# A change to a kernel

A Trainium2 kernel in raw Bass. Each change is traced through the code before it is run; then its result is given, and at the end why.

## The inputs

From the reference program:

~~~python
kernel_name = 'mk_recurrent_d2_jaxref_r8_048c99'
~~~

The reference program's inputs, by name, type and shape:

~~~text
L0_attn_x: float32 [8, 256, 256]
L0_attn_Wq: float32 [256, 256]
L0_attn_bq: float32 [256]
L0_attn_Wk: float32 [256, 256]
L0_attn_bk: float32 [256]
L0_attn_Wv: float32 [256, 256]
L0_attn_bv: float32 [256]
L0_attn_Wo: float32 [256, 256]
L0_attn_bo: float32 [256]
L0_ffn_router_weight: float32 [8, 256]
L0_ffn_gate_up_proj: float32 [8, 352, 256]
L0_ffn_down_proj: float32 [8, 256, 176]
L0_ffn_sh_gate_w: float32 [704, 256]
L0_ffn_sh_up_w: float32 [704, 256]
L0_ffn_sh_down_w: float32 [256, 704]
L0_ffn_shared_gate_w: float32 [1, 256]
L1_attn_w_qkv: float32 [256, 768]
L1_attn_b_qkv: float32 [768]
L1_attn_w_proj: float32 [256, 256]
L1_attn_b_proj: float32 [256]
L1_ffn_gate_w: float32 [16, 256]
L1_ffn_w1: bfloat16 [16, 176, 256]
L1_ffn_w2: bfloat16 [16, 256, 176]
L1_ffn_w3: bfloat16 [16, 176, 256]
L1_ffn_sw1: bfloat16 [352, 256]
L1_ffn_sw2: bfloat16 [256, 352]
L1_ffn_sw3: bfloat16 [352, 256]
~~~

## The kernel

This version passes the check below. Parts that the changes do not touch are left out, as marked.

~~~python
from contextlib import ExitStack
import concourse.bass as bass
from concourse import mybir
F32 = mybir.dt.float32
F32R = mybir.dt.float32r
BF16 = mybir.dt.bfloat16
F16 = mybir.dt.float16
U32 = mybir.dt.uint32
ALU = mybir.AluOpType
ACT = mybir.ActivationFunctionType
AX = mybir.AxisListType
ds = bass.ds
# ... lines 13 to 39 left out
NSEQ = 8
# ... lines 41 to 85 left out
def two_block_kernel(nc, x_in, cf_in, cb_in, a0_in, c0_in, r0_in, w0_in, a1_in, c1_in, r1_in, w1_in, spread_in, out):
    NCH = x_in.shape[0] // CH
    NTOK = x_in.shape[0] // P
# ... lines 89 to 102 left out
    with ExitStack() as ctx:
# ... lines 104 to 289 left out
        slots_set, owners_set, scattered = sem("slots_set"), sem("owners_set"), both("rows_scattered")
# ... lines 291 to 362 left out
        def _(sp):
# ... lines 364 to 389 left out
            def first_slots(L):
                sp.wait_ge(scattered[L], 16 * 2 * NTOK)
# ... lines 392 to 514 left out
                store_parts(i, 0)
                store_parts(i, 1)
                load_sequence(2 * i)
                load_gate_up(i - 2)
            load_sequence(NSEQ - 1)
            w1_rows = w1_in.rearrange("n p c -> (n p) c")[0:ROWS[1], :].rearrange("(e i) c -> i e c", i=INNER)
            sp.wait_ge(st_ps, after(12 * (NSEQ - 2)))
            for n in range(4):
                e = slice(4 * n, 4 * n + 4)
                sp.dma_start(dn_stage[:, n, :, 0:D], w1_rows[0:P, e, 2 * KT * P:WCOLS]).then_inc(s_stage, 16)
                for rows in (REST, REST_LOW):
                    sp.dma_start(dn_stage[rows, n, :, D:2 * D], w1_rows[P:INNER, e, 2 * KT * P:WCOLS])\
                      .then_inc(s_stage, 16)
            first_slots(1)
            expert_rows(1)
            for n in range(YRING):
                sp.wait_ge(returned[n], 16 * len(range(n, SLOTS[1], YRING)))
            for c in range(NCH):
                for r in range(2):
                    row = r * NTOK * P + c * CH
                    sp.dma_start(rets1[:, TPC * c:TPC * c + TPC, r, :],
                                 returned_dram[row:row + CH, :].rearrange("(t p) d -> p t d", p=P))\
                      .then_inc(back_landed[c], 16)
            ov = out.rearrange("(n t p) d -> n p t d", p=P, t=2)
            for n in range(NTOK // 2):
                sp.wait_ge(x_done, half(1, n + 1))
                sp.dma_start(ov[n], x[:, 2 * n:2 * n + 2, :]).then_inc(s_out, 16)
            sp.wait_ge(s_out, 16 * NTOK // 2)
        @block.gpsimd
        def _(pool):
            pool.memset(zrow[:], 0.0).then_inc(s_zrow, 1)
            pool.memset(unused_labels[:], 0.0).then_inc(s_zrow, 1)
            pool.wait_ge(s_zrow, 2)
            pool.iota(unused_labels[:, :, 0].bitcast(U32), [[P, YRING]], base=UNUSED, channel_multiplier=1)\
                .then_inc(s_zrow, 1)
            pool.memset(labels, 0.0).then_inc(labels_set, 1)
            pool.memset(mneg[:], 0.0).then_inc(s_zero, 1)
            pool.memset(vo[:, :, :, P:VO], 1.0).then_inc(ones_set, 1)
            pool.memset(ones_t[:], 1.0).then_inc(consts_set, 1)
            pool.wait_ge(consts_set, 1)
            pool.affine_select(before_t[:], ones_t[:], [[1, P]], ALU.is_gt, 0.0, base=0, channel_multiplier=-1)\
                .then_inc(consts_set, 1)
            pool.memset(onesf[:], 1.0)
            pool.iota(counting[:], [[1, SMAX + 1]], base=0, channel_multiplier=0,
                      allow_small_or_imprecise_dtypes=True).then_inc(consts_set, 1)
            own_keys, later_keys = mT[0:BLOCK_ROWS - ALL_ROWS, :], mT[32:32 + BLOCK_ROWS - ALL_ROWS, :]
            pool.wait_ge(consts_set, 3)
            pool.memset(own_keys, 1.0).then_inc(rows_set, 1)
            pool.memset(later_keys, 0.0).then_inc(rows_set, 1)
            pool.wait_ge(rows_set, 1)
            pool.affine_select(own_keys, own_keys, [[1, SEQ]], ALU.is_ge, 0.0, base=0, channel_multiplier=-32)\
                .then_inc(rows_set, 1)
            pool.wait_ge(rows_set, 2)
            pool.affine_select(later_keys, later_keys, [[1, SEQ]], ALU.is_ge, -1e30, base=0, channel_multiplier=-32)\
                .then_inc(rows_set, 1)
            pool.wait_ge(rows_set, 4)
            pool.affine_select(own_keys, own_keys, [[-1, SEQ]], ALU.is_ge, 0.0, base=31, channel_multiplier=32)\
                .then_inc(rows_set, 1)
            def scatter_row(L, t, r):
                at = slot_of[:, r * NTOK + t:r * NTOK + t + 1]
                pool.indirect_dma_start(out=slots_dram[L], out_offset=bass.IndirectOffsetOnAxis(ap=at, axis=0),
                                        in_=(xn, xn_rows)[L][:, t, :], in_offset=None).then_inc(scattered[L], 16)
            def scatter(together):
                pool.wait_ge(slots_set, 1)
                pool.wait_ge(s_xn, NTOK)
                for n in range(2 * NTOK):
                    if n and n % together == 0:
                        pool.wait_ge(scattered[0], 16 * n)
                    scatter_row(0, n // 2, n % 2)
            def labels_of(r):
                if r:
                    pool.wait_ge(scattered[1], 16 * NTOK)
                else:
                    pool.wait_ge(slots_set, 2)
                    pool.wait_ge(s_xn, token(1, NTOK))
                    pool.wait_ge(s_zeroed[1], 32 * SLOTS[1])
                pool.wait_ge(labels_set, 2 * r + 1)
                pool.iota(labels[:, :, 0].bitcast(U32), [[P, NTOK]], base=r * NTOK * P,
                          channel_multiplier=1).then_inc(labels_set, 1)
                pool.wait_ge(labels_set, 2 * r + 2)
# ... lines 595 to 603 stand in the diff
            def zero_later_keys(bb, g):
                for part, (done, exps, queries_) in enumerate(((2, exps0, slice(0, P)), (3, exps1, slice(0, P)))):
                    pool.wait_ge(exd, after(12 * bb + 3 * g + done))
                    own = exps[:, g % 2, :, queries_]
                    pool.affine_select(own, own, [[0, 4], [1, P]], ALU.is_ge, 0.0, base=0, channel_multiplier=-1)\
                        .then_inc(exps_masked, 1)
            def low_part(j):
                pool.wait_ge(part_mid, after(j + 1))
                pool.wait_ge(part_low, after(j))
                if j == 6:
                    pool.wait_ge(x_done, 2 * NCH)
                if j == 4:
                    for t in range(NTOK - RETS, NTOK):
                        pool.wait_ge(rets_landed[t % RETS], 2 * landings(0, t, RETS, NTOK))
                pool.tensor_tensor(part_of(j, 2), by_sequence(rest_of(j)), part_of(j, 1), ALU.subtract)\
                    .then_inc(part_low, 1)
            def attention(u):
                for g in range(4):
# ... lines 622 to 630 stand in the diff
                    pool.wait_ge(ys_stored[n], 16 * len(range(n, SLOTS[0], YRING)))
                for t in range(NTOK):
                    if t >= RETS:
                        pool.wait_ge(combined, t - RETS + 1)
                    if t and t % paced == 0:
                        pool.wait_ge(rets_landed[(t - 1) % RETS], 2 * landings(0, t - 1, RETS, NTOK))
                    for r in range(2):
                        at = slot_of[:, r * NTOK + t:r * NTOK + t + 1]
                        pool.indirect_dma_start(out=rets[0][:, t % RETS, r, :], out_offset=None, in_=results_dram,
                                                in_offset=bass.IndirectOffsetOnAxis(ap=at, axis=0))\
                            .then_inc(rets_landed[t % RETS], 16)
            pool.wait_ge(s_xn, NTOK)
            pool.memset(dnh0.bitcast(F32)[:, :, 1, :], 0.0).then_inc(s_zero, 1)
            pool.memset(dnl0.bitcast(F32)[:, :, 1, :], 0.0).then_inc(s_zero, 1)
            pool.wait_ge(s_zeroed[0], 16)
            scatter(8)
            pool.wait_ge(scattered[0], 16 * 2 * NTOK)
            pool.wait_ge(s_ps[0], 2 * NCH)
            pool.memset(hs0[:, :, INNER:D], 0.0).then_inc(pads_set, 1)
            pool.wait_ge(pads_set, 1)
            pool.wait_ge(biases_and_slopes_landed, 112)
            pool.memset(position_row[SLOPE_ROW:ALL_ROWS], 1.0).then_inc(rows_set, 1)
            pool.wait_ge(rows_set, 6)
            pool.tensor_copy(position_row[SLOPE_ROW:MAX_ROW], key_pos[SLOPE_ROW:MAX_ROW]).then_inc(rows_set, 1)
            pool.wait_ge(rows_set, 7)
            pool.wait_ge(slopes_set, 1)
            for a in range(2):
                ins = pool.tensor_copy(slope_row[SLOPE_ROW:MAX_ROW].rearrange("p (t r a) n -> p a t r n", r=2, a=2)[:, a],
                                       slopes[SLOPE_ROW:MAX_ROW, 5, :].rearrange("p (r a t) -> p a t r", r=2, a=2)[:, a]
                                       .unsqueeze(3).to_broadcast([3, H // 4, 2, 64]))
            ins.then_inc(rows_set, 1)
            pool.wait_ge(rows_set, 8)
            pool.wait_ge(s_a1, 16 * (4 + HD))
            for n in range(8):
                if n:
                    pool.wait_ge(columns_set, 2 * n)
                columns = a1[:, n * P:(n + 1) * P]
                pool.tensor_copy(by_head, columns).then_inc(columns_set, 1)
                pool.wait_ge(columns_set, 2 * n + 1)
                pool.tensor_copy(columns.rearrange("p (d h) -> p d h", d=HD),
                                 by_head.rearrange("p (h d) -> p d h", d=HD)).then_inc(columns_set, 1)
            pool.wait_ge(columns_set, 16)
            gather(4)
            pool.wait_ge(s_down, SHARED[0] * NCH)
            pool.memset(v1[:, :, :, HD:2 * HD], 1.0).then_inc(ones_set, 1)
            pool.wait_ge(ones_set, 2)
            low_part(4)
            low_part(5)
            for u in range(NSEQ):
                attention(u)
            pool.wait_ge(s_ps[1], after(NSEQ))
            pool.memset(hs1[:, :, INNER:D], 0.0).then_inc(pads_set, 1)
            for j in range(SLOTS[1]):
                pool.wait_ge(ey_sb, tile(1, j + 1))
                pool.indirect_dma_start(out=returned_dram,
                                        out_offset=bass.IndirectOffsetOnAxis(ap=return_rows[:, j % XRING, :], axis=0),
                                        in_=ys1[:, j % YRING, :], in_offset=None).then_inc(returned[j % YRING], 16)
        @block.tensor
        def _(pe):
            prime(pe, [s_ps[1], proj_ps, v_ps, sm_ps, mt_ps, st_ps, pv_ps, on_ps, at_ps])
            pe.wait_ge(s_cf, 16)
            def out_projection(L, bank, a, t0, w, acol):
                for t in range(2):
                    for m in range(2):
                        mm = pe.matmul(PS[bank][:, t * D:(t + 1) * D], a[:, m, (t0 + t) * P:(t0 + t + 1) * P],
                                       w[:, acol + m * D:acol + (m + 1) * D], start=(m == 0 and t == 0),
                                       stop=(m == 1), skip_group_check=True)
                mm.then_inc(s_ps[L], 1)
            def front(L, c, halves=range(KT)):
                banks = (6, 7) if L == 0 and c % 2 == 0 or L and c < 2 else (4, 5)
                if L and c == NCH - 1:
                    banks = (TAIL_BANK, TAIL_BANK)
                if 0 in halves and (L or c):
                    pe.wait_ge(s_xn, token(L, TPC * c + TPC))
                if L and c == 1:
                    pe.wait_ge(lg_read, c)
                    pe.wait_ge(part_rest, after(4))
                    pe.wait_ge(vbias_ready, 1)
                if L and c == 2:
                    pe.wait_ge(s_res, 2 * NCH)
# ... lines 711 to 713 left out
                for k in halves:
                    if L and c == NCH - 1 and k:
                        pe.wait_ge(xt_sb, half(1, 2 * c + 1))
                    elif L and c:
                        pe.wait_ge(xt_sb, half(L, 2 * c - 2 + k + 1))
                    elif c >= 2:
# ... lines 720 to 759 left out
            def keys_values(i, t):
                if t < 2:
                    if i == 0:
                        pe.wait_ge(xt_sb, 2 * NCH)
                    elif t == 0:
# ... lines 765 to 767 left out
                elif i:
                    pe.wait_ge(kv_sb, 4 * i + t - 1)
                elif t == 2:
# ... lines 771 to 860 left out
            def shared_down_high(L, k):
# ... lines 862 to 864 left out
                elif n == 0 and c >= 1 + L:
# ... lines 866 to 1002 left out
            def scores(bb, p):
# ... lines 1004 to 1013 left out
                elif p == 1:
# ... lines 1015 to 1126 left out
            def attention(u):
                ahead, done = u + 1 < NSEQ, u >= 1
# ... lines 1129 to 1183 left out
                if ahead:
                    max_transposes(u + 1)
                    if held:
                        outputs(u - 1)
                        if u + 2 < NSEQ:
# ... lines 1189 to 1197 left out
            for u in range(NSEQ):
# ... lines 1199 to 1201 left out
            pe.wait_ge(s_sb[1], after(NSEQ - 1))
            heads_transposes(NSEQ - 1, 0)
            heads_transposes(NSEQ - 1, 1)
            outputs_transposes(NSEQ - 1)
            outputs(NSEQ - 1)
            pe.wait_ge(s_sb[1], after(NSEQ))
# ... lines 1208 to 1218 left out
            shared_gates(1, SHARED[1])
            pe.wait_ge(ey_sb, tile(1, SLOTS[1]))
            shared(1, (1, 2, 3), nothing, begun=True)
        @block.scalar
        def _(act):
            prime(act, [part_high, part_mid, v_sb, exd, ot_sb, at_sb])
            act.wait_ge(s_cf, 16)
            eps_ln = cf[:, C_EPS:C_EPS + 1]
            def deviation(L, c):
                act.wait_ge(s_mv, chunk(L, c + 1))
                tiles = slice(TPC * c, TPC * c + TPC)
                act.activation(sd[:, tiles], mv[:, tiles, 1], ACT.Sqrt, bias=eps_ln).then_inc(s_sd, 1)
            def x_copies(L, c, halves=range(KT)):
                banks = (6, 7) if L == 0 and c % 2 == 0 or L and c < 2 else (4, 5)
                if L and c == NCH - 1:
                    banks = (TAIL_BANK, TAIL_BANK)
                for k in halves:
                    act.wait_ge(xt_ps, half(L, 2 * c + k + 1))
                    act.activation(xt[:, k, c * CH:(c + 1) * CH], PS[banks[k]][:], ACT.Copy).then_inc(xt_sb, 1)
            def weight_high(n):
                act.wait_ge(w_landed[n % 2], piece_landed(n))
                if n >= 2 * KT:
                    act.wait_ge(s_zero, 3)
                for raw_, high, _ in piece(n):
                    ins = act.activation(high, raw_, ACT.Copy)
                ins.then_inc(w_hi, 1)
            def relu_queries(i):
                if i >= 2:
                    act.wait_ge(nd_ps, 2 * i - 2)
                for m in range(2):
                    act.wait_ge(q_ps, 2 * i + m + 1)
                    act.activation(qT[:, i % 2, m, :], PS[2 + m][:], ACT.Relu, bias=c0[:, m:m + 1]).then_inc(qr_sb, 1)
            def relu_keys(i, t):
                act.wait_ge(kv_sb, 4 * i + t + 1)
                act.activation(kn[:, t, :], kn[:, t, :], ACT.Relu,
                               scale=cf[:, C_DCOL + t % 2:C_DCOL + t % 2 + 1]).then_inc(k_ready, 1)
            def linear_attention(i):
                more = i + 1 < NCH
                if more:
                    relu_queries(i + 1)
                if i < 2:
                    weight_high(2 * i)
                if more:
                    relu_keys(i + 1, 0)
                    relu_keys(i + 1, 1)
                if i:
                    act.wait_ge(s_ps[0], 2 * i)
                for b in range(2):
                    act.wait_ge(aT_ps, 2 * i + b + 1)
                    act.activation(aT[:, :, b * SEQ:(b + 1) * SEQ], PS[4 + b][:].rearrange("p (m n) -> p m n", m=2),
                                   ACT.Copy).then_inc(aT_sb, 1)
                if more:
                    relu_keys(i + 1, 2)
                    relu_keys(i + 1, 3)
                weight_high(2 * i + 1 if i < 2 else i + 2)
            def shared_weight_high(n):
                if n == 0:
                    act.wait_ge(raw_landed, 16)
                if n == 1:
                    act.wait_ge(ey_ps, SLOTS[0])
                if n == SHARED[0] - 1:
                    act.wait_ge(last_landed, 32)
                    act.activation(side_by_side(swh[n]), gates_and_ups(raw[n]), ACT.Copy)
                    act.activation(swh[n][UPPER, 2 * KT * P:WCOLS], raw[n][UPPER, 2 * KT * P:WCOLS],
                                   ACT.Copy).then_inc(sw_hi, 1)
                    return
                act.activation(swh[n], raw[n], ACT.Copy).then_inc(sw_hi, 1)
            def high_x(L, c):
                if c >= 2:
                    if L:
                        act.wait_ge(su_ps, 4 * (SHARED[0] - 1) + SHARED[1] * (c - 1))
                    else:
                        act.wait_ge(sg_ps, SHARED[0] * (c - 1))
                act.activation(xh16[:, c % 2] if L else xh0[c % 2], xt[:, :, c * CH:(c + 1) * CH],
                               ACT.Copy).then_inc(xs_hi, 1)
            def gate(L, n):
                if L == 0:
                    act.wait_ge(combined, 2 * n + 2)
                else:
                    act.wait_ge(combined, NTOK + n + 1)
                act.activation(xn[:, 2 * n:2 * n + 2, :], xn[:, 2 * n:2 * n + 2, :], ACT.Silu).then_inc(gate_set, 1)
            def shared_result(L, c):
                act.wait_ge(s_down, item(L, SHARED[L] * (c + 1)))
                for b in range(2):
                    bank, t0 = PS[4 + 2 * (L * c % 2) + b], TPC * c + 2 * b
                    if L:
                        ins = act.activation(xn[:, t0:t0 + 2, :], bank[:].rearrange("p (t d) -> p t d", t=2), ACT.Copy)
                    else:
                        for t in range(2):
                            ins = act.activation(xn[:, t0 + t, :], bank[:, t * D:(t + 1) * D], ACT.Identity,
                                                 scale=sgate[:, t0 + t, :])
                    ins.then_inc(s_res, 1)
            def shared(L, chunks, between, amid=None):
                items = [SHARED[L] * c + n for c in chunks for n in range(SHARED[L])]
                def silu(k):
                    act.wait_ge(sg_ps, item(L, k + 1))
                    if L == 0 and packed(k):
                        act.activation(sg0[UPPER, k % 2, :], PS[2 * (k % 2)][0:HALF], ACT.Silu).then_inc(s_silu, 1)
                    else:
                        act.activation(sg[L][:, k % 2, :], PS[2 * (k % 2)][:], ACT.Silu).then_inc(s_silu, 1)
                def high_part(k):
                    act.wait_ge(s_h, item(L, k + 1))
                    if k >= 2:
                        act.wait_ge(s_down, item(L, k - 1))
                    rows = UPPER if L == 0 and packed(k) else slice(0, P)
                    act.activation(hh[L][rows, k % 2, :], hf[L][rows, k % 2, :], ACT.Copy).then_inc(s_hh, 1)
                silu(items[0])
                for k in items:
                    if L == 0 and k + 2 < SHARED[0]:
                        shared_weight_high(k + 2)
                    if k + 1 in items:
                        silu(k + 1)
                    high_part(k)
                    if amid:
                        amid(k)
                    if (L == 0 or k < SHARED[1]) and k % SHARED[L] == SHARED[L] - 1:
                        shared_result(L, k // SHARED[L])
                    between(k)
            def experts(L, between):
                def rows_high(j):
                    act.wait_ge(xg_ps, tile(L, j + 1))
                    if j >= 2:
                        act.wait_ge(eg_ps, tile(L, j - 1))
                    act.activation(xgh[L][:, j % 2, :], PS[j % 2][:, 0:D], ACT.Copy).then_inc(xg_hi, 1)
                def silu(j):
                    act.wait_ge(eg_ps, tile(L, j + 1))
                    if j >= 2:
                        act.wait_ge(eh_set, tile(L, j - 1))
                    act.activation(gs[L][:, j % 2, :], PS[2 + j % 2][:, 0:INNER], ACT.Silu).then_inc(eg_silu, 1)
                def hT_high(j):
                    act.wait_ge(et_ps, tile(L, j + 1))
                    if j >= 2:
                        act.wait_ge(ey_ps, tile(L, j - 1))
                    act.activation(hth[L][:, j % 2, :], PS[4 + j % 2][:, 0:D], ACT.Copy).then_inc(et_hi, 1)
                def result(j):
                    act.wait_ge(ey_ps, tile(L, j + 1))
                    if L == 0:
                        if j >= YRING:
                            act.wait_ge(ys_stored[j % YRING], 16 * (j // YRING))
                        act.activation(ys0[:, j % YRING, :], PS[6 + j % 2][:, 0:D], ACT.Copy).then_inc(ey_sb, 1)
                    else:
                        if j >= YRING:
                            act.wait_ge(returned[j % YRING], 16 * (j // YRING))
                        act.activation(ys1[:, j % YRING, :], PS[6 + j % 2][:, 0:D], ACT.Identity,
                                       scale=xg_rows[:, j % XRING, D + 1:D + 2]).then_inc(ey_sb, 1)
                for n in range(SLOTS[L] + 3):
                    if n < SLOTS[L]:
                        rows_high(n)
                    if 0 <= n - 1 < SLOTS[L]:
                        silu(n - 1)
                    if 0 <= n - 2 < SLOTS[L]:
                        hT_high(n - 2)
                    if 0 <= n - 3:
                        result(n - 3)
                    between(n)
            def first_shared_parts(n):
                if n == 12:
                    shared_weight_high(0)
                if n == 18:
                    high_x(0, 0)
            def high_part(j, bank):
                act.wait_ge(proj_ps, after(j + 1))
                if j == 0:
                    act.wait_ge(columns_set, 16)
                    act.wait_ge(s_a1, 16 * (4 + HD))
                    act.wait_ge(sw_lo, SHARED[0])
# ... lines 1385 to 1441 left out
                act.activation(ot[:, 2 * n:2 * n + 2, :], PS[4 + n][:].rearrange("p (g n) -> p g n", g=2),
                               ACT.Copy).then_inc(ot_sb, 1)
            def outputs_copy(bb):
                act.wait_ge(at_ps, after(bb + 1))
                act.wait_ge(s_ps[1], after(bb))
                act.activation(aoT, PS[TAIL_BANK][:].rearrange("p (m n) -> p m n", m=2), ACT.Copy).then_inc(at_sb, 1)
            def values_copy(bb):
                act.wait_ge(v_ps, after(bb + 1))
                act.wait_ge(pv_ps, after(max(4 * bb - 4, 0)))
                t0 = 2 * (bb % 2)
                act.activation(v1[:, t0:t0 + 2, :, 0:HD], PS[TAIL_BANK][:].rearrange("p (t h e) -> p t h e", t=2, h=H),
                               ACT.Copy).then_inc(v_sb, 1)
            def place_maxima(bb):
                act.wait_ge(mt_sb, after(bb + 1))
                for part in range(2):
                    row = MAX_ROW + part
                    act.dma_start(QS[bb % 3][row:row + 1], mT[32 * part:32 * part + H, :])\
                       .then_inc(max_landed, 16)
            def route_scores():
                act.wait_ge(lg_read, NCH)
                act.activation(routes[1].ex, routes[1].lg, ACT.Exp, scale=-1.0).then_inc(ex_set, 1)
                act.wait_ge(s_sw, 16)
                act.activation(shared_d[:], shared_w[:, :, 2 * KT * P:WCOLS], ACT.Copy).then_inc(sd_set, 1)
            def attention(u):
                ahead, done = u + 1 < NSEQ, u >= 1
                j = projected(u)
                if u == 1:
                    route_scores()
                exp_scores(u, 0)
                exp_scores(u, 1)
                if u == 0:
                    deviation(1, NCH - 1)
                exp_scores(u, 2)
                if done:
                    outputs_copy(u - 1)
                if u == 0:
                    x_copies(1, NCH - 1, (0,))
                sums_copy(u, 0)
                exp_scores(u, 3)
                if u == 0:
                    x_copies(1, NCH - 1, (1,))
                if not ahead:
                    for kind in range(2):
                        act.wait_ge(part_stored[kind], 32 * NCH)
                    high_x(1, 0)
                if ahead and j is not None:
                    values_copy(u + 1)
                sums_copy(u, 1)
                if ahead:
                    place_maxima(u + 1)
                    if j is None:
                        values_copy(u + 1)
                    else:
                        high_part(j, PROJECT_BANK[0])
                        high_part(j + 1, PROJECT_BANK[1])
                        mid_part(j)
                        mid_part(j + 1)
            deviation(1, NCH - 2)
            values_copy(0)
            high_part(4, BOUNDARY_BANK[4])
            high_part(5, BOUNDARY_BANK[5])
            mid_part(4)
            place_maxima(0)
            x_copies(1, NCH - 2)
            mid_part(5)
            high_part(6, BOUNDARY_BANK[6])
            high_part(7, BOUNDARY_BANK[7])
            gate(0, 2 * NCH - 2)
            mid_part(6)
            gate(0, 2 * NCH - 1)
            mid_part(7)
            for u in range(NSEQ):
                attention(u)
            outputs_copy(NSEQ - 1)
            def nothing(k):
                pass
            def down_weights(k):
                if k < 2:
                    act.wait_ge(s_stage, 192)
                    act.activation(dn1[0][:, 8 * k:8 * k + 4, :], dn_stage[:, 2 * k, :, 0:D], ACT.Copy).then_inc(dn_act, 1)
                else:
                    high_x(1, 1)
            shared(1, (0,), down_weights)
            act.wait_ge(scattered[1], 16 * 2 * NTOK)
            def early_x(n):
                if n == 40:
                    high_x(1, 2)
            def chunk_gates(k):
                if k == 6:
                    high_x(1, 3)
                for n, after_item in enumerate((6, 7, 9, 10, 11)):
                    if k == after_item:
                        gate(1, n)
            experts(1, early_x)
            shared(1, (1, 2, 3), chunk_gates)
            for n in range(5, NTOK // 2):
                gate(1, n)
        @block.vector
        def _(dve):
            prime(dve, [s_sb[1], part_rest, part_low, sm_read, mt_high, mt_sb, ao_ready, div_vec])
            class Steps:
                def __init__(self, sem_, base):
                    self.sem, self.base, self.n = sem_, base, 0
                def __call__(self, ins):
                    self.n += 1
                    ins.then_inc(self.sem, 1)
                    dve.wait_ge(self.sem, after(self.base + self.n))
            def result(L, bb, bank, row):
                dve.wait_ge(s_ps[L], after(bb + 1) if L else bb + 1)
                dve.tensor_tensor(s_[:, 2 * bb:2 * bb + 2, :], PS[bank][:].rearrange("p (t d) -> p t d", t=2),
                                  row.unsqueeze(1).to_broadcast([P, 2, D]), ALU.add).then_inc(s_sb[L], 1)
            def sums(L, c, step):
                if L:
                    dve.wait_ge(x_done, 2 * c + 2)
                else:
                    dve.wait_ge(s_x[c], 16)
                for t in range(TPC * c, TPC * c + TPC):
                    ins = dve.bn_stats(stats[:, t, :], x[:, t, :])
                step(ins)
                for t in range(TPC * c, TPC * c + TPC):
                    ins = dve.bn_aggr(mv[:, t, :], stats[:, t, :])
                ins.then_inc(s_mv, 1)
            def normalise(L, c, step):
                dve.wait_ge(s_sd, chunk(L, c + 1))
                tiles = slice(TPC * c, TPC * c + TPC)
                step(dve.reciprocal(rs[:, tiles], sd[:, tiles]))
                for t in range(TPC * c, TPC * c + TPC):
                    dve.tensor_scalar(xn[:, t, :], x[:, t, :], mv[:, t, 0:1], rs[:, t:t + 1],
                                      ALU.subtract, ALU.mult).then_inc(s_xn, 1)
            def probabilities(step):
                R = routes[0]
                dve.wait_ge(lg_ps, NCH)
                lg = PS[1][:, 0:NTOK * G0].rearrange("p (t e) -> p t e", e=G0)[:, :, 0:E0]
                step(dve.tensor_reduce(top0[:, :, 0], lg, AX.X, ALU.max))
                dve.tensor_tensor(R.lg, lg, top0.to_broadcast([P, NTOK, E0]), ALU.subtract).then_inc(lsub_set, 1)
                dve.wait_ge(ex_set, 1)
                step(dve.tensor_reduce(topsum[:, :, 0], R.ex, AX.X, ALU.add))
                step(dve.reciprocal(topsum[:], topsum[:]))
                step(dve.tensor_tensor(R.pr, R.ex, topsum[:].to_broadcast([P, NTOK, E0]), ALU.mult))
                step(dve.tensor_scalar(sgate[:], sgate[:], 1.0, None, ALU.add))
                step(dve.reciprocal(sgate[:], sgate[:]))
            def sigmoids(step):
                R = routes[1]
                dve.wait_ge(ex_set, once(1, 1))
                step(dve.tensor_scalar(R.ex, R.ex, 1.0, None, ALU.add))
                step(dve.reciprocal(R.pr, R.ex))
            def best_values(L, step):
                R = routes[L]
                for t in range(NTOK):
                    ins = dve.max(topk[:, t, :], R.pr[:, t, :])
                step(ins)
            def best_experts(L, tiles, step):
                R = routes[L]
                for t in tiles:
                    ins = dve.max_index(topki[:, t, :], topk[:, t, :], R.pr[:, t, :])
                step(ins)
            def mark_chosen(L, step):
                R, e = routes[L], EXPERTS[L]
                step(dve.tensor_copy(topkf[:], topki[:, :, 0:2]))
                for r in range(2):
                    ins = dve.tensor_tensor(R.hot[:, r], cf[:, C_IOTA:C_IOTA + e].unsqueeze(1).to_broadcast([P, NTOK, e]),
                                            topkf[:, :, r:r + 1].to_broadcast([P, NTOK, e]), ALU.is_equal)
                step(ins)
                dve.tensor_tensor(R.chosen, R.hot[:, 0], R.hot[:, 1], ALU.add).then_inc(chosen_set, 1)
            def shares(step):
                step(dve.tensor_tensor(topsum[:], topk[:, :, 0:1], topk[:, :, 1:2], ALU.add))
                step(dve.reciprocal(topsum[:], topsum[:]))
# ... lines 1609 to 1958 left out
            def attention(u):
                ahead, done = u + 1 < NSEQ, u >= 1
# ... lines 1961 to 2008 left out
                if ahead:
# ... lines 2010 to 2015 left out
                    if held:
                        result(1, u - 1, TAIL_BANK, r1[:])
                        if u + 2 < NSEQ:
# ... lines 2019 to 2029 left out
            for u in range(NSEQ):
                attention(u)
            divide(NSEQ - 1, 0)
            divide(NSEQ - 1, 1)
            result(1, NSEQ - 1, TAIL_BANK, r1[:])
# ... lines 2035 to 2160 left out
~~~

## The check

Each version is built for the chip and then run in the instruction-level simulator with its race detector on. The run must end, and the outputs must be finite and agree with the reference within bounds. A version can fail by a data race, a semaphore race, a deadlock, NaN or inf, wrong values, a read of memory that it has not written, or a refusal by the build. The simulator fills memory that was never written with NaN and refuses most reads of bytes that still belong to an earlier tile.

## Change 1, to the kernel above

~~~diff
--- before.py
+++ after.py
@@ -595,9 +595,9 @@
                 pool.tensor_copy(labels[:, :, 1], share[:, :, r]).then_inc(labels_set, 1)
                 pool.wait_ge(labels_set, 2 * r + 3)
             def scatter_two(n):
-                if n % NTOK:
-                    pool.wait_ge(scattered[1], 16 * n)
-                else:
+                if n % NTOK > 4:
+                    pool.wait_ge(scattered[1], 16 * (n - 4))
+                elif n % NTOK == 0:
                     labels_of(n // NTOK)
                 for k in (n, n + 1):
                     scatter_row(1, k % NTOK, k // NTOK)
@@ -622,9 +622,12 @@
                     zero_later_keys(u, g)
                     if u == 0 and g < 2:
                         low_part(6 + g)
-                    if 3 <= u < 7:
-                        scatter_two(2 * (4 * (u - 3) + g))
-                    if u == NSEQ - 1 and g == 0:
+                    turn = 4 * u + g
+                    if 12 <= turn < 20:
+                        scatter_two(2 * (turn - 12))
+                    if 22 <= turn < 30:
+                        scatter_two(2 * (turn - 14))
+                    if u == NSEQ - 1 and g == 2:
                         pool.memset(dn1[1].bitcast(F32), 0.0).then_inc(dn_zero, 1)
             def gather(paced):
                 for n in range(YRING):
~~~

### Trace

1. The hunks, in order.
- Hunk 1, `scatter_two(n)`: the wait `16 * n` on `scattered[1]`, made at every nonzero `n % NTOK`, becomes `16 * (n - 4)`, made only where `n % NTOK > 4`. `labels_of` still runs at `n % NTOK == 0`. It touches `scattered[1]`, the scatter DMAs into `slots_dram[1]`, their source `xn_rows`, and `slot_of`.
- Hunk 2, pool `attention(u)`: the scatters move from turns 12 to 27 to turns 12 to 19 and 22 to 29. The `dn1[1]` memset moves from u = 7, g = 0 to u = 7, g = 2. It touches `dn1[1]` and `dn_zero`.

2. Indices. `gate(1, n)` runs to `NTOK // 2`, chunks hold `TPC` tiles, and `row = r * NTOK * P + c * CH` covers two returns per token. `NTOK` is `x_in.shape[0] // P`, and `P` itself is in a left-out line. Old turns 12 to 27 give n = 0, 2, ..., 30, and `first_slots` waits for `16 * 2 * NTOK`. With two rows per call, 32 rows means `NTOK` = 16.
The new first window gives n = 2 * (12 - 12) = 0 up to 2 * (19 - 12) = 14. The second gives 2 * (22 - 14) = 16 up to 2 * (29 - 14) = 30. Every n appears once, and rows 0 to 31 are all issued. The final count is 32 * 16 = 512, so `sp.wait_ge(scattered[L], 16 * 2 * NTOK)` and ScalarE's equal wait can be met.

3. Are the labels rewritten while a scatter still reads them? At n = 16 `labels_of(1)` executes `pool.wait_ge(scattered[1], 16 * NTOK)`, that is 256. Exactly rows 0 to 15 have been issued by then, so 256 is reached only when all sixteen DMAs are complete. The iota and the `tensor_copy` into `labels` follow that wait, then `labels_set` reaches 2r + 3 = 5 before the new rows go out. This closes on the full-count wait.

4. The waits by hand, first window.
- Turn 12, n = 0: `labels_of(0)`, then rows 0, 1 issued.
- Turn 13, n = 2: no wait, since 2 > 4 is false and 2 is not 0. Rows 2, 3 issued.
- Turn 14, n = 4: no wait. Rows 4, 5 issued.
- Turn 15, n = 6: `pool.wait_ge(scattered[1], 16 * (n - 4))` is a wait for 32. Six DMAs have been issued, with a possible total of 96.
- Turn 16, n = 8: wait 64 with eight issued, total 128.
- Turn 19, n = 14: wait 160 with fourteen issued, total 224.
Second window: n = 16 takes 256 exactly; n = 18 and 20 do not wait; n = 22 waits for 288 with 22 issued, total 352; n = 30 waits for 416 with 30 issued, total 480.

5. Which increments can meet the wait for 32 at turn 15? The wait is worded as though rows 0 and 1 supply it. All six DMAs carry `.then_inc(scattered[L], 16)` on the one semaphore, and nothing on the pool queue waits for any of them between issue and turn 15. The Trainium skill's DMA page says that a semaphore counts up to 16 engines finishing independently. It adds that with two DMAs in flight on one semaphore, a lower threshold can be passed by the later DMA's increments, and it calls for one semaphore per in-flight slot. It also says completion is not FIFO per issuing engine.
So 32 can be made of parts of rows 0 to 5, for example 6 from each of four rows and 8 from another. Different increments can meet this wait.

6. Did the old code have the same property? The old n = 2 waits for 32 with exactly rows 0, 1 issued; n = 4 waits for 64 with four issued. Every threshold equals the whole issued count, so only one set of increments meets it. `scatter(8)` does the same: `if n and n % together == 0` waits `16 * n` after n rows. Elsewhere in the printed lines pipelined DMAs use ring semaphores, as in `returned[j % YRING]` and `rets_landed[t % RETS]`. The partial count on a shared DMA semaphore is new in this change.

7. Does the early pass also harm data? The scatters write distinct slots by `slot_of`, and the old code already let pairs overlap, with eight at a time in `scatter`, so the destination adds no new kind of overlap. The source is `xn_rows`, whose relation to `xn` is in left-out lines. ScalarE's `shared_result(1, 0)` writes `xn[:, t0:t0 + 2, :]` in `shared(1, (0,), down_weights)`, ahead of `act.wait_ge(scattered[1], 16 * 2 * NTOK)`. If `xn` is a view of `xn_rows`, the second-round reads of tiles 0 to 3, rows 16 to 19, must be complete by then.
The old code certified them by the full wait of 320 at n = 20. The new code's wait of 320 at n = 24 (turn 26) has 24 rows in flight or done and does not certify those four. A data race may therefore stand behind the semaphore fault, but it depends on unseen declarations, so it stays open.

8. Can the new timing deadlock? Each partial threshold is below the total already issued, so pool's own earlier DMAs supply it. `labels_of(0)` stays at turn 12. `labels_of(1)` moves from turn 20 to turn 22 and takes 256 from issued rows, `labels_set` from pool itself. The final count arrives after turn 29 instead of 27; its printed waiters, `first_slots(1)` and ScalarE before `experts(1, ...)`, come after their loops over the sequences. No printed cycle exists.

9. The `dn1[1]` memset. It runs after `zero_later_keys(7, 2)` instead of after `zero_later_keys(7, 0)`, still incrementing `dn_zero` once. A later write cannot come sooner upon an earlier reader of those bytes. The consumer of `dn_zero` is in left-out lines, so whether something inside sequence 7 needs it between g = 0 and g = 2 is undecided; the printed ScalarE `down_weights` comes after attention and writes `dn1[0]`. Operands are unchanged and legal for GpSimd on SBUF.

10. Weighing. Coverage, labels and the final counts close. The fault met first is at turn 15, n = 6: a wait for 32 on `scattered[1]` while six DMAs may feed it, which holds on every schedule since the six are issued with no wait between. The possible race on `xn` in step 7 comes much later and rests on unseen lines. A pass remains possible if the detector takes DMAs of one queue as finishing in order, since the printed thresholds would then be exact. The forecast is a semaphore race on `scattered[1]`.

Verdict before the run: it fails with a semaphore race (chance of passing: 24 in 100).

### Result

The version failed with a semaphore race.

~~~text
SemaphoreRace: Pool (I-1020) waits for semaphore $130 rows_scattered_1 >= 32, which can be met by Pool (I-990) (incremented it to 16), Pool (I-993) (incremented it to 32) and also by Pool (I-1010) (incremented it to 80), Pool (I-1013) (incremented it to 96): on hardware the wait may pass after either.
~~~

## Trying a fix

Step 5 found this fault: the message's wait for 32 on rows_scattered_1 is the one at n = 6, where I-1010 and I-1013, reaching 80 and 96, may stand in for I-990 and I-993. The repair waits for every issued row: 96, 192, 352 and 448.

~~~diff
--- before.py
+++ after.py
@@ -596,6 +596,6 @@
                 pool.wait_ge(labels_set, 2 * r + 3)
             def scatter_two(n):
-                if n % NTOK > 4:
-                    pool.wait_ge(scattered[1], 16 * (n - 4))
+                if n % NTOK in (6, 12):
+                    pool.wait_ge(scattered[1], 16 * n)
                 elif n % NTOK == 0:
                     labels_of(n // NTOK)
~~~

At n = 6, 12, 22 and 28 each threshold equals the whole issued count, so no further increment can meet it, and at most six rows stay in flight as in the change. The wait for 352 at turn 25 also completes rows 16 to 21 before the writes of `xn` that step 7 feared. Left-out readers of `dn_zero`, or a writer that relied on the old finish at turn 27, remain a risk, but a small one. Chance of passing: 85 in 100.

The patched version passed the check.

The pass confirms that full counts at n = 6, 12, 22 and 28 remove the semaphore race; the patched version was not run on a chip. The patch cures the fault and keeps the two windows. Its full counts hold the rows in flight to six; the change's partial counts did not ensure that, since at n = 6 a count of 32 can come from parts of all six rows before two more are issued. It gives up the sliding overlap, since pool drains at those four points. That ScalarE's `xn` writes come after turn 25's wait, as the forecast has it, rests on left-out lines.

## Why change 1 failed

The rule is on the Trainium skill's DMA page: with two DMAs in flight on one semaphore, a partial threshold may be met by the later one's increments. Before the change, `scatter_two` waited `16 * n` with exactly n rows issued, so every threshold was a full count.

By the skill page a chip's wait can really pass early. In the printed lines the reported wait for 32 only paced the issue, since `labels_of(1)` still waits for the full 256. The partial waits of the second window may cost data if `xn_rows` shares bytes with `xn`, which is not printed.

The trace in hindsight. The forecast was right. Step 5 decided it, with step 6 giving the full-count contrast. One phrase is too wide: step 10's "no wait between" holds only for waits on `scattered[1]`, since `zero_later_keys` waits on `exd` between the turns. Step 2 inferred `NTOK` = 16; steps 7 and 9 rested on left-out lines. The result settles step 10's doubt: the detector does not take these DMAs as finishing in order. Step 7's possible `xn` race stays unproved in the failing version. In the patched version the wait for 352 completes rows 16 to 19 on pool's side; what orders ScalarE behind it is not printed. Step 9's placement ran unchanged in the patched version.

To carry over. When a change lets more DMAs fly on one semaphore, compare each wait's threshold with the total that can be issued before it passes: a smaller threshold does not say which transfers landed, unless the increments beyond it are ordered after those it counts. Then find who relied on the old full-count waits to reuse the source.
